# # Reordering of the attention-to-FFN hand-over across the four compute engines, with an earlier final `total`

A Trainium2 kernel in raw Bass, reviewed for correctness before it was run.

## The reference

~~~python
import numpy as np
import jax
import jax.numpy as jnp
def _softmax(x, axis=-1):
    return jax.nn.softmax(x, axis=axis)
def _gelu(x):
    return jax.nn.gelu(x, approximate=True)
def _silu(x):
    return jax.nn.silu(x)
def _sigmoid(x):
    return jax.nn.sigmoid(x)
def _layernorm(x, axis=-1, eps=1e-05):
    m = jnp.mean(x, axis=axis, keepdims=True)
    v = jnp.var(x, axis=axis, keepdims=True)
    return (x - m) / jnp.sqrt(v + eps)
def _scatter_add(tgt, idx, src, axis=0):
    return tgt.at[idx].add(src)
def _segment_sum(src, seg, n):
    return jax.ops.segment_sum(src, seg, n)
kernel_name = 'mk_adaln_d1_jaxref_r8_f70f1d'
def setup_inputs(seed: int=0):
    np.random.seed(seed)
    _w = jnp.asarray
    def _L0_attn_setup():
        import jax, jax.numpy as jnp
        import numpy as np
        EMBED_DIM = 128
        N_HEADS = 16
        HEAD_DIM = EMBED_DIM // N_HEADS
        MAX_REL = 64
        B, S = (4, 128)
        key = jax.random.key(seed)
        ks = jax.random.split(key, 10)
        sc = 1.0 / np.sqrt(EMBED_DIM)
        return {'q': jax.random.normal(ks[0], (B, S, EMBED_DIM), jnp.float32), 'Wq': jax.random.normal(ks[1], (EMBED_DIM, EMBED_DIM), jnp.float32) * sc, 'bq': jax.random.normal(ks[2], (EMBED_DIM,), jnp.float32) * 0.02, 'Wk': jax.random.normal(ks[3], (EMBED_DIM, EMBED_DIM), jnp.float32) * sc, 'bk': jax.random.normal(ks[4], (EMBED_DIM,), jnp.float32) * 0.02, 'Wv': jax.random.normal(ks[5], (EMBED_DIM, EMBED_DIM), jnp.float32) * sc, 'bv': jax.random.normal(ks[6], (EMBED_DIM,), jnp.float32) * 0.02, 'Wo': jax.random.normal(ks[7], (EMBED_DIM, EMBED_DIM), jnp.float32) * sc, 'bo': jax.random.normal(ks[8], (EMBED_DIM,), jnp.float32) * 0.02, 'rel_table': jax.random.normal(ks[9], (2 * MAX_REL + 1, HEAD_DIM), jnp.float32) * 0.02}
    _L0_attn_in = _L0_attn_setup()
    def _L0_ffn_setup():
        import jax, jax.numpy as jnp
        import numpy as np
        EMB, HID, E, TOPK = (128, 512, 8, 2)
        key = jax.random.key(seed)
        ks = jax.random.split(key, 10)
        s = 0.02
        return {'x': jax.random.normal(ks[0], (4, 256, EMB), jnp.float32), 'rw1': s * jax.random.normal(ks[1], (EMB, HID), jnp.float32), 'rb1': jnp.zeros((HID,), jnp.float32), 'rw2': s * jax.random.normal(ks[2], (HID, E), jnp.float32), 'rb2': jnp.zeros((E,), jnp.float32), 'w1': s * jax.random.normal(ks[3], (E, EMB, HID), jnp.float32), 'b1': jnp.zeros((E, HID), jnp.float32), 'w2': s * jax.random.normal(ks[4], (E, HID, EMB), jnp.float32), 'b2': jnp.zeros((E, EMB), jnp.float32)}
    _L0_ffn_in = _L0_ffn_setup()
    _L0_c = _w((lambda *s: np.random.randn(*s).astype(np.float32) * 0.05)(16, 128))
    _L0_wmod = _w((lambda *s: np.random.randn(*s).astype(np.float32) * 0.05)(128, 6 * 128) * 128 ** (-0.5))
    _d = {'L0_attn_q': _L0_attn_in['q'], 'L0_attn_Wq': _L0_attn_in['Wq'], 'L0_attn_bq': _L0_attn_in['bq'], 'L0_attn_Wk': _L0_attn_in['Wk'], 'L0_attn_bk': _L0_attn_in['bk'], 'L0_attn_Wv': _L0_attn_in['Wv'], 'L0_attn_bv': _L0_attn_in['bv'], 'L0_attn_Wo': _L0_attn_in['Wo'], 'L0_attn_bo': _L0_attn_in['bo'], 'L0_attn_rel_table': _L0_attn_in['rel_table'], 'L0_ffn_rw1': _L0_ffn_in['rw1'], 'L0_ffn_rb1': _L0_ffn_in['rb1'], 'L0_ffn_rw2': _L0_ffn_in['rw2'], 'L0_ffn_rb2': _L0_ffn_in['rb2'], 'L0_ffn_w1': _L0_ffn_in['w1'], 'L0_ffn_b1': _L0_ffn_in['b1'], 'L0_ffn_w2': _L0_ffn_in['w2'], 'L0_ffn_b2': _L0_ffn_in['b2'], 'L0_c': _L0_c, 'L0_wmod': _L0_wmod}
    _x0 = _d['L0_attn_q']
    _d['L0_attn_q'] = jax.random.normal(jax.random.fold_in(jax.random.key(seed), 1), (16, 256, 128), dtype=_x0.dtype)
    del _x0
    return _d
def reference(L0_attn_q, L0_attn_Wq, L0_attn_bq, L0_attn_Wk, L0_attn_bk, L0_attn_Wv, L0_attn_bv, L0_attn_Wo, L0_attn_bo, L0_attn_rel_table, L0_ffn_rw1, L0_ffn_rb1, L0_ffn_rw2, L0_ffn_rb2, L0_ffn_w1, L0_ffn_b1, L0_ffn_w2, L0_ffn_b2, L0_c, L0_wmod):
    def _L0_attn_ref(q, Wq, bq, Wk, bk, Wv, bv, Wo, bo, rel_table):
        import jax, jax.numpy as jnp
        import numpy as np
        EMBED_DIM = 128
        N_HEADS = 16
        HEAD_DIM = EMBED_DIM // N_HEADS
        MAX_REL = 64
        B, S = (4, 128)
        b, s, e = q.shape
        h, d = (N_HEADS, HEAD_DIM)
        Q = (q @ Wq + bq).reshape(b, s, h, d).transpose(0, 2, 1, 3)
        K = (q @ Wk + bk).reshape(b, s, h, d).transpose(0, 2, 1, 3)
        V = (q @ Wv + bv).reshape(b, s, h, d).transpose(0, 2, 1, 3)
        scores = jnp.einsum('bhid,bhjd->bhij', Q, K) / jnp.sqrt(jnp.asarray(d, q.dtype))
        pos = jnp.arange(s)
        rel_idx = jnp.clip(pos[None, :] - pos[:, None] + MAX_REL, 0, 2 * MAX_REL)
        rel_emb = rel_table[rel_idx]
        scores = scores + jnp.einsum('bhid,ijd->bhij', Q, rel_emb)
        attn = jax.nn.softmax(scores, axis=-1)
        ctx = jnp.einsum('bhij,bhjd->bhid', attn, V)
        ctx = ctx.transpose(0, 2, 1, 3).reshape(b, s, e)
        return ctx @ Wo + bo
    def _L0_ffn_ref(x, rw1, rb1, rw2, rb2, w1, b1, w2, b2):
        import jax, jax.numpy as jnp
        import numpy as np
        EMB, HID, E, TOPK = (128, 512, 8, 2)
        B, S, D = x.shape
        logits = jax.nn.silu(jnp.einsum('bsd,dh->bsh', x, rw1) + rb1)
        logits = jnp.einsum('bsh,he->bse', logits, rw2) + rb2
        k_logits, k_index = jax.lax.top_k(logits, TOPK)
        k_prob = jax.nn.softmax(k_logits, axis=-1)
        xf = x.reshape(B * S, D)
        k_index_f = k_index.reshape(B * S, TOPK)
        k_prob_f = k_prob.reshape(B * S, TOPK)
        out = jnp.zeros_like(xf)
        for e in range(E):
            we = jnp.sum(jnp.where(k_index_f == e, k_prob_f, 0.0), axis=-1)
            h = jax.nn.silu(xf @ w1[e] + b1[e]) @ w2[e] + b2[e]
            out = out + we[:, None] * h
        return out.reshape(B, S, D)
    x = L0_attn_q
    mod = (_silu(L0_c) @ L0_wmod).reshape(L0_c.shape[0], 6, 1, -1)
    sa, ca, ga, sb, cb, gb = (mod[:, 0], mod[:, 1], mod[:, 2], mod[:, 3], mod[:, 4], mod[:, 5])
    ga = (2 * (ga >= 0) - 1) * jnp.maximum(jnp.abs(ga), 0.25)
    gb = (2 * (gb >= 0) - 1) * jnp.maximum(jnp.abs(gb), 0.25)
    h = _layernorm(x, axis=-1) * (1 + ca) + sa
    x = x + ga * _L0_attn_ref(h, L0_attn_Wq, L0_attn_bq, L0_attn_Wk, L0_attn_bk, L0_attn_Wv, L0_attn_bv, L0_attn_Wo, L0_attn_bo, L0_attn_rel_table)
    h = _layernorm(x, axis=-1) * (1 + cb) + sb
    x = x + gb * _L0_ffn_ref(h, L0_ffn_rw1, L0_ffn_rb1, L0_ffn_rw2, L0_ffn_rb2, L0_ffn_w1, L0_ffn_b1, L0_ffn_w2, L0_ffn_b2)
    return x
_drawn_inputs = setup_inputs
def setup_inputs(seed=0):
    import zlib
    import numpy as np
    out = dict(_drawn_inputs(seed))
    spreads = {'L0_ffn_rb1': (0.0, 0.8),
     'L0_ffn_rb2': (0.0, 0.431),
     'L0_ffn_b1': (0.0, 0.8),
     'L0_ffn_b2': (0.0, 0.482)}
    factors = {'L0_attn_bq': 25.976,
     'L0_attn_bk': 64.0,
     'L0_attn_bv': 8.0,
     'L0_attn_bo': 8.0,
     'L0_attn_rel_table': 8.0,
     'L0_ffn_rw1': 4.614,
     'L0_ffn_rw2': 4.428,
     'L0_ffn_w1': 6.155,
     'L0_ffn_w2': 5.551}
    for name, (base, spread) in spreads.items():
        noise = np.random.default_rng([zlib.crc32(name.encode()), seed]).standard_normal(out[name].shape)
        drawn = base * np.exp(spread * noise) if base else spread * noise
        out[name] = jnp.asarray(drawn.astype(out[name].dtype))
    for name, factor in factors.items():
        out[name] = (out[name] * factor).astype(out[name].dtype)
    return out
~~~

## The kernel before

This version passed the check below.

Parts that the change does not touch are left out, as marked.

~~~python
import concourse.bass as bass
from concourse import mybir
from contextlib import ExitStack
B, S, E = 16, 256, 128
H, D = 16, 8
REL = 64
HID, EXP = 512, 8
EPS = 1e-5
TT = B * S // 128
JB = S // 128
FP = mybir.dt.float32
FR = mybir.dt.float32r
U32 = mybir.dt.uint32
ALU = mybir.AluOpType
ACT = mybir.ActivationFunctionType
AX = mybir.AxisListType
def rep(ap, axis, n):
    shape = list(ap.shape)
    shape.insert(axis, n)
    return ap.unsqueeze(axis).broadcast_to(shape)
HG = H // 4
PAIRS = H // 2
STEPS = B * PAIRS
AHEAD = 6
SLOTS = 8
STAGES = 4
RINGS = 4
RW = 3 * REL
PITCH = 320
BASES = (2 * REL - 1, 0)
COLS = (0, S - RW)
FIRST = slice(0, 4)
REST = slice(4, TT)
LATE = B - 2
SENDS = {b: (b - 5,) for b in range(5, B - 1)}
SENDS[B - 1] = B - 6, B - 5
START = 7
M_SLOTS = ((("q23", 1),), (("k01", 1),), (("k23", 1),), (("logits", -3), ("v", 1)),
           (("y", -1), ("nh", 2)), (("u01", -2),), (("u23", -2),), (("q01", 2),))
X_SLOTS = ((), (("rank", -4),), (("turn", -2),), (("tally", 1 - B),), (("rows", -3),), (("back", -2),), (("t", -1),), ())
W_SLOTS = ((2, (1,)), (3, (0,)), (3, (1,)), None, (0, (0, 1)), (1, (0,)), (1, (1,)), (2, (0,)))
BY_ACT = ("y", "nh", "back")
M_LAST = (("logits", B - 3), ("y", B - 1), ("u01", B - 2), ("u23", B - 2), ("logits", B - 2), ("u01", B - 1),
          ("u23", B - 1), ("logits", B - 1))
X_LAST = (("turn", B - 2), ("rows", B - 3), ("t", B - 1), ("back", B - 2), ("rank", B - 3), ("turn", B - 1),
          ("rows", B - 2), ("back", B - 1), ("rows", B - 1), ("rank", B - 1))
M_OF, X_OF = {}, {}
M_DONE, X_DONE = {}, {}
M_FULL, X_FULL, M_TAKEN, X_TAKEN = {}, {}, {}, {}
def list_jobs(of, done, slots, last, filled, taken):
    full = dve = act = 0
    for b in range(B):
        for p in range(PAIRS):
            jobs = [(name, b + shift) for name, shift in slots[p]
                    if 0 <= b + shift < B and (name != "rank" or (b + shift) % 2)
                    and (name != "tally" or b == B - 1)]
            done[b, p] = full, dve, act
            if jobs:
                of[b, p] = jobs
                full += 1
                by_act = sum(name in BY_ACT for name, _ in jobs)
                act += by_act
                dve += len(jobs) - by_act
# ... lines 64 to 71 left out
list_jobs(M_OF, M_DONE, M_SLOTS, M_LAST, M_FULL, M_TAKEN)
list_jobs(X_OF, X_DONE, X_SLOTS, X_LAST, X_FULL, X_TAKEN)
def so_far(done, b, p):
    n = PAIRS * b + p + 1
    at = n // PAIRS, n % PAIRS
    return done[at] if at in done else done["end"]
CT = 512
CHUNKS = B * S // CT
CK = CT // 128
EARLY = slice(0, 2 * CK)
LATER = slice(2 * CK, TT)
HK = HID // 128
TOKENS = B * S
ET = 384
EK = ET // 128
MOST = -(-TOKENS // ET)
AREA = TOKENS + ET
ROW = E + 1
JOBS = (2 * TOKENS + EXP * (ET - 1)) // ET
UNUSED = EXP * AREA
KNOWN = 12
FULL = -(-(2 * S * KNOWN - EXP * (ET - 1)) // ET)
HELD = 10
PARTS = 2 * HK
DEEP = 4
AHEAD_PARTS = PARTS * (FULL - 1) + 1
SOONER = PARTS + 21
NO_ROW = 2 * TOKENS
def program(nc, q, Wq, bq, Wk, bk, Wv, bv, Wo, bo, rel, rw1, rb1, rw2, rb2, w1, b1, w2, b2, c,
            wmod, out):
    x_v = q.rearrange("b (n p) e -> p (b n) e", p=128)
    out_v = out.rearrange("b (n p) e -> p (b n) e", p=128)
    with ExitStack() as ctx:
        def sb(name, shape, dt=FP):
            return ctx.enter_context(nc.sbuf_tensor(name, shape, dt))
        X = sb("X", [128, TT, E])
        ident = sb("ident", [128, 128])
        modT = sb("modT", [128, 6, B])
        mv = sb("mv", [128, TT, 2])
        rstd = sb("rstd", [128, TT])
        rw1_s = sb("rw1_s", [128, HID])
        rw2_s = sb("rw2_s", [128, HK, 128])
        rb1T = sb("rb1T", [128, HK])
        rb2T = sb("rb2T", [128, 1])
        b1T = sb("b1T", [128, EXP, HK])
        b2T = sb("b2T", [128, EXP])
        rows = sb("rows", [128, 2, RINGS, 2, ROW])
        slot_u = sb("slot_u", [128, 2, TT], U32)
        earlier = sb("earlier", [128, TT + 1, EXP])
        ones = sb("ones", [128, 128])
        p2 = sb("p2", [128, TT])
        firstrow = sb("firstrow", [128, JOBS], U32)
        expert = sb("expert", [128, JOBS], U32)
        fill = sb("fill", [128, EK, ROW])
        slots_d = nc.dram_tensor("slots_d", (UNUSED + ET, ROW), FP, kind="Internal").ap()
        filled = ctx.enter_context(nc.semaphore("filled"))
        sent = [ctx.enter_context(nc.semaphore(f"sent{k}")) for k in range(RINGS)]
# ... lines 129 to 134 left out
        pairs_d = nc.dram_tensor("pairs_d", (EXP, 2, 128, 2, HID), FP, kind="Internal").ap()
        block = ctx.enter_context(nc.Block(no_gpsimd_drain=True))
        def sm(name):
            return ctx.enter_context(nc.semaphore(name))
        planned = sm("planned")
        attention(nc, block, sm, planned, x_v, X, ident, modT, mv, rstd, Wq, bq, Wk, bk, Wv, bv, Wo, bo, rel, c, wmod,
                  ahead, rw1_s, rb1T, rw2_s, rb2T, w1, w2, pairs_d, rows, slot_u, earlier, ones,
                  slots_d, sent, p2, firstrow, expert, fill, filled, b1T, b2T, out_v)
def past(engine, semaphore, count):
# ... lines 144 to 149 left out
def attention(nc, block, sm, planned, x_v, X, ident, modT, mv, rstd, Wq, bq, Wk, bk, Wv, bv, Wo, bo, rel, c, wmod,
              ahead, rw1_s, rb1T, rw2_s, rb2T, w1, w2, pairs_d, rows, slot_u, earlier, ones,
              slots_d, sent, p2, firstrow, expert, fill, filled, b1T, b2T, out_v):
    ctx = ExitStack()
    with ctx:
        def t(name, shape, dt=FP):
            return ctx.enter_context(nc.sbuf_tensor(name, shape, dt))
        dist_d = nc.dram_tensor("dist_d", (SLOTS, 2, 2, 128, PITCH), FP, kind="Internal").ap()
# ... lines 158 to 183 left out
        Tst = t("Tst", [128, 2, RW], FR)
        stats = t("stats", [128, TT, 6])
        tmp = t("tmp", [128, TT])
        nrm = t("nrm", [128, 2, E])
        hT = t("hT", [128, S])
# ... lines 189 to 209 left out
        logitT = t("logitT", [128, S])
        logit = t("logit", [128, TT, EXP])
        ahead_of = t("ahead_of", [128, 4, EXP, EXP])
        least = t("least", [128, EXP, EXP])
        place = t("place", [128, 4, EXP])
        places = t("places", [128, 2])
        chosen = t("chosen", [128, 2, TT, EXP])
        both = t("both", [128, 4, EXP])
        slot_c = t("slot_c", [128, 2, 4, EXP])
        slot_f = t("slot_f", [128, 2, 4])
        vals = t("vals", [128, 2, TT, EXP])
        v12 = t("v12", [128, 2, TT])
        token = t("token", [128, 2, TT])
        lower = t("lower", [128, 128])
        steps = t("steps", [128, EXP, MOST])
        until = t("until", [128, EXP, EXP])
        total = t("total", [128, EXP])
        cnt = t("cnt", [128, EXP])
        cnt_u = t("cnt_u", [128, EXP], U32)
# ... lines 229 to 240 left out
        def early(name, shape, dt=FP):
            return attention_tiles.enter_context(nc.sbuf_tensor(name, shape, dt))
# ... lines 243 to 248 left out
        NS = early("NS", [128, 2, 2, 2, S])
        P = early("P", [128, 2, 2, 2, S])
        V = early("V", [128, 2, JB, HG, 4, HG, D])
        PT = early("PT", [128, 2, 4, 2 * S])
        attention_tiles.close()
        results_d = nc.dram_tensor("results_d", (2 * TOKENS, E), FP, kind="Internal").ap()
        with ExitStack() as weight_tiles:
            wUp = weight_tiles.enter_context(nc.sbuf_tensor("wUp", [128, DEEP, 2, HID], FR))
            wDown = weight_tiles.enter_context(nc.sbuf_tensor("wDown", [128, DEEP, 2, HID], FR))
        y1 = t("y1", [128, TT, E])
        y2 = t("y2", [128, TT, E])
        x = t("x", [128, DEEP, EK, ROW])
        xH = t("xH", [128, 2, ET], FR)
        xL = t("xL", [128, 2, ET], FR)
        F = t("F", [128, HK, ET])
        yE = t("yE", [128, 2, ET])
        FH = t("FH", [128, 2, HK, ET], FR)
        FL = t("FL", [128, 2, HK, ET], FR)
        y = t("y", [128, HELD, EK, E])
        row_u = t("row_u", [128, JOBS, EK], U32)
        p1 = t("p1", [128, TT])
        gbR = t("gbR", [B, E])
        def pt(name, shape):
            return ctx.enter_context(nc.psum_tensor(name, shape, FP))
# ... lines 273 to 303 left out
        m_full, m_dve, m_act, x_full, x_dve, x_act = (
            sm("m_full"), sm("m_dve"), sm("m_act"), sm("x_full"), sm("x_dve"), sm("x_act"))
        halved, squashed, measured, norm2_done, mix_done, mix_late, choice, slot_link, slotted, moved = (
            sm("halved"), sm("squashed"), sm("measured"), sm("norm2_done"), sm("mix_done"),
            sm("mix_late"), sm("choice"), sm("slot_link"), sm("slotted"), sm("moved"))
# ... lines 309 to 330 left out
        W_DMAS = 1 + 4 + 4 + 1
# ... lines 332 to 451 left out
        def _(pool):
# ... lines 453 to 465 left out
            def stack(b, par, i):
# ... lines 467 to 470 left out
                then(pool.tensor_tensor(part[:], xqk[:, i, :, :], rep(low[:], 1, 2).broadcast_to([128, 2, S]),
                                        ALU.mult))
                pool.tensor_tensor(dst[:, par, at, :], xqk[:, i, :, :], part[:].bitcast(FP), ALU.subtract)\
                    .then_inc(stack_done, 1)
            def normalise(b):
                at = slice(2 * b, 2 * b + 2)
                then(pool.tensor_tensor(nrm[:], X[:, at, :], mv[:, at, 0:1].broadcast_to([128, 2, E]), ALU.subtract))
                pool.tensor_tensor(nrm[:], nrm[:], rep(rstd[:, at], 2, E), ALU.mult).then_inc(nrm_done, 1)
            def split_piece(n):
# ... lines 480 to 482 left out
                pool.wait_ge(pair_high, n + 1)
                pool.tensor_tensor(pair[:, 1, :], raw[:], pair[:, 0, :].bitcast(FP), ALU.subtract)\
                    .then_inc(pair_done, 1)
            pool.wait_ge(taken, 1)
# ... lines 487 to 497 left out
            pool.affine_select(out=lower[:], in_=ones[:], compare_op=ALU.is_gt, fill=0.0, base=0,
                               pattern=[[1, 128]], channel_multiplier=-1)
            pool.iota(earlier[:, 0, :], [[AREA // 128, EXP]], base=0, channel_multiplier=0,
                      allow_small_or_imprecise_dtypes=True)
            pool.iota(steps[:], [[0, EXP], [ET, MOST]], base=0, channel_multiplier=0,
# ... lines 503 to 513 left out
            def widen(b):
                pool.wait_ge(linv_done, b + 1)
                past(pool, ctx_full, b)
                pool.tensor_copy(linvD[:].rearrange("p q a g d -> p (q a g) d"),
                                 rep(linv[:].rearrange("p q a g -> p (q a g)"), 2, D)).then_inc(linv_wide, 1)
            def normalise_again(r):
                at = slice(2 * r, 2 * r + 2)
                pool.wait_ge(measured, 2 * r + 2)
                past(pool, x_full, X_FULL["turn", r - 1] if r > 0 else 0)
                then(pool.tensor_scalar(var2[:], mv2[:, :, 1], EPS, None, ALU.add))
                then(pool.tensor_tensor(rstd2[:], var2[:], power[:], ALU.pow))
# ... lines 525 to 527 left out
                then(pool.tensor_tensor(rstd2[:], rstd2[:], tmp2[:], ALU.mult))
                then(pool.tensor_tensor(n2[:], X[:, at, :], mv2[:, :, 0:1].broadcast_to([128, 2, E]), ALU.subtract))
                pool.tensor_tensor(n2[:], n2[:], rep(rstd2[:], 2, E), ALU.mult).then_inc(norm2_done, 1)
            def mix(r, half):
# ... lines 532 to 534 left out
            def fill_rows(r):
                pool.wait_ge(x_act, X_TAKEN["back", r][1])
                pool.tensor_copy(rows[:, 1, r % RINGS, :, 0:E], rows[:, 0, r % RINGS, :, 0:E])
                pool.tensor_copy(rows[:, :, r % RINGS, :, E:ROW].rearrange("p j k a -> p j (k a)"),
                                 token[:, :, 2 * r:2 * r + 2]).then_inc(moved, 1)
            def send(r):
                pool.wait_ge(slotted, r // 2 + 1)
                pool.wait_ge(moved, r + 1)
                for j in range(2):
                    for k in range(2):
                        n = 2 * r + k
                        pool.indirect_dma_start(
                            out=slots_d,
                            out_offset=bass.IndirectOffsetOnAxis(ap=slot_u[:, j, n:n + 1], axis=0),
                            in_=rows[:, j, r % RINGS, k, :], in_offset=None).then_inc(sent[r % RINGS], 16)
            def send_result(j):
                pool.wait_ge(y_rows, j + 1)
# ... lines 552 to 557 left out
            for b in range(B):
                live = b < B - 1
                if b > 1:
                    normalise_again(b - 2)
                if b > 0:
                    widen(b - 1)
# ... lines 564 to 579 left out
                        pool.wait_ge(m_full, so_far(M_DONE, b - 1, 4)[0])
                    normalise(b + 2)
                if live:
                    pool.wait_ge(m_dve, so_far(M_DONE, b, 1)[1])
                    stack(b + 1, (b + 1) % 2, 2)
                for r in SENDS.get(b, ()):
                    send(r)
                if live:
                    pool.wait_ge(m_dve, so_far(M_DONE, b, 2)[1])
                    stack(b + 1, (b + 1) % 2, 3)
                split_piece(b)
                if b > 1:
                    fill_rows(b - 2)
                if b > 1:
                    mix(b - 2, 0)
            normalise_again(B - 2)
            widen(B - 1)
            mix(B - 3, 1)
            fill_rows(B - 2)
            normalise_again(B - 1)
            send(B - 4)
            send(B - 3)
            fill_rows(B - 1)
            send(B - 2)
            send(B - 1)
            for j in range(JOBS):
                send_result(j)
            for c in range(CHUNKS):
                at = slice(CK * c, CK * c + CK)
                pool.wait_ge(gated, c + 1)
                pool.tensor_tensor(y2[:, at, :], y2[:, at, :], X[:, at, :], ALU.add).then_inc(added, 1)
        @block.scalar
        def _(act):
            act.dma_start(relA[:], rel[0:128, :]).then_inc(rel_in, 16)
            for k, w in enumerate((Wq, Wk)):
                act.dma_start(Wqk_in[:, k, :], w).then_inc(qk_in, 16)
            act.wait_ge(c_in, 16)
            act.activation(c_e[:], c_s[:], ACT.Exp, scale=-1.0).then_inc(c_done, 1)
# ... lines 618 to 665 left out
            def sums(b):
                act.wait_ge(ctx_full, b + 1)
                past(act, ctx_done, b)
                act.activation(lrow[:], psO[:, S:2 * S], ACT.Copy).then_inc(lrow_done, 1)
            def back(r, src):
                past(act, sent[r % RINGS], 64 * (r // RINGS))
                act.activation(rows[:, 0, r % RINGS, :, 0:E], src, ACT.Copy).then_inc(x_act, 1)
            def step(b, p):
                at = before(b, p)
# ... lines 675 to 683 left out
                for name, of in X_OF.get((b, p), ()):
                    if name in BY_ACT:
                        act.wait_ge(x_full, X_DONE[b, p][0] + 1)
                        act.wait_ge(dist_out, min(PAIRS * b + p + AHEAD + 1, STEPS))
                        back(of, spare)
                if p in (6, 7) and b > 1:
                    squash(b - 2, p - 6)
# ... lines 691 to 728 left out
                        split_x(j + 1)
                    if k > 0:
                        split_f(j, k - 1)
                elif k == HK and j < JOBS:
                    split_f(j, HK - 1)
                elif k == HK + 1 and j >= 2:
                    rows_out(j - 2)
            def parts(first, last):
                for n in range(first, last):
                    part(n // PARTS, n % PARTS)
            for b in range(B):
                if b == 1:
                    act.wait_ge(taken, 3)
                for p in range(PAIRS):
                    step(b, p)
            gather(B - 1, PAIRS - 1)
            sums(B - 1)
            split_x(0)
            parts(0, 2)
            act.wait_ge(m_full, M_FULL["y", B - 1])
            take("y", B - 1, banks[1])
            parts(2, 3)
            parts(3, 4)
            squash(B - 2, 0)
            squash(B - 2, 1)
            act.wait_ge(x_full, X_FULL["back", B - 2])
            back(B - 2, area)
            parts(4, 10)
            parts(10, 12)
            squash(B - 1, 0)
            squash(B - 1, 1)
            parts(12, 16)
            act.wait_ge(x_full, X_FULL["back", B - 1])
            back(B - 1, area)
            parts(16, 17)
            parts(17, 18)
            parts(18, 21)
            parts(21, SOONER)
            pad(act, range(EXP // 2, EXP))
            parts(SOONER, AHEAD_PARTS)
            act.wait_ge(gates_turned, 1)
            act.activation(gbR[:], psM[0:B, 0:E], ACT.Copy).then_inc(gates_out, 1)
            parts(AHEAD_PARTS, PARTS * (JOBS + 2))
            act.wait_ge(probs, 1)
            act.activation(p2[:], p2[:], ACT.Exp).then_inc(probs, 1)
            act.wait_ge(probs, 5)
            for c in range(CHUNKS):
                weighted_part(c)
        @block.tensor
        def _(pe):
            pe.wait_ge(ident_done, 2)
            pe.wait_ge(rel_rows, 2)
            pe.transpose(psT[:, 0, 0:128], relR[:].rearrange("r a s d -> r (a s d)"), ident[:])
            pe.transpose(psT[:, 0, 128:129], relRb[:].rearrange("r a s d -> r (a s d)"),
                         ident[0:1, 0:1]).then_inc(rel_turned, 1)
            pe.wait_ge(c_done, 3)
# ... lines 785 to 800 left out
            def project(name, b, bank, half=0):
# ... lines 802 to 812 left out
                elif name in ("u01", "u23"):
                    pe.wait_ge(x_dve, X_TAKEN["turn", b][0])
                    if b == 0:
                        pe.wait_ge(halved, 1)
# ... lines 817 to 836 left out
            def extra(name, r, spare):
                if name == "turn":
                    pe.wait_ge(norm2_done, r + 1)
                    for k in range(2):
                        mm = pe.transpose(spare[:, k, :], n2[:, k, :], ident[:])
                elif name == "back":
                    for k in range(2):
                        mm = pe.transpose(spare[:, k, :], h2T[:, 128 * k:128 * k + 128], ident[:])
# ... lines 845 to 848 left out
                elif name == "tally":
                    pe.wait_ge(totalled, 1)
                    mm = pe.matmul(spare[:, 0, 0:EXP], ones[:], total[:], start=True, stop=True)
                elif name == "rows":
                    pe.wait_ge(m_dve, M_TAKEN["logits", r][0])
                    for k in range(2):
                        mm = pe.transpose(spare[:, k, :], logitT[:, 128 * k:128 * k + 128], ident[:])
                else:
                    m = r // 2
                    pe.wait_ge(choice, 9 * m + 9)
                    pe.matmul(spare[:, 0, 0:4 * EXP], lower[:], both[:].rearrange("p k e -> p (k e)"),
                              start=True, stop=False)
                    mm = pe.matmul(spare[:, 0, 0:4 * EXP], ones[:],
                                   earlier[:, 4 * m:4 * m + 4, :].rearrange("p k e -> p (k e)"),
                                   start=False, stop=True)
                mm.then_inc(x_full, 1)
# ... lines 865 to 878 left out
            def scores(b, p, of=None, at_step=None):
# ... lines 880 to 900 left out
                if of:
                    mm.then_inc(dist_done, 1)
            def turn(b, p):
                s = PAIRS * b + p
                for h in range(2):
# ... lines 906 to 952 left out
            def step(b, p):
                if (b, p) > (0, 0):
                    turn(*before(b, p))
                later, after = shifted(b, p, AHEAD), shifted(b, p, 1)
                for name, of in X_OF.get((b, p), ()):
# ... lines 958 to 1025 left out
            def parts(first, last):
                for n in range(first, last):
                    part(n // PARTS, n % PARTS)
            def closing(n):
                if n < 2:
# ... lines 1031 to 1036 left out
                    past(pe, m_act, M_TAKEN[M_LAST[n - 2]][1])
                project(*M_LAST[n], banks[n % 2]).then_inc(m_full, 1)
            def closing_extra(n):
                dve_done, act_done = X_TAKEN[X_LAST[n - 1]] if n else X_DONE["end"][1:]
                past(pe, dist_out, STEPS)
                past(pe, x_dve, dve_done)
                past(pe, x_act, act_done)
                extra(*X_LAST[n], area)
            for b in range(B):
                for p in range(PAIRS):
                    step(b, p)
            turn(B - 1, PAIRS - 1)
            weigh(B - 1, 2, (1,))
            closing_extra(0)
            weigh(B - 1, 3, (0, 1))
            closing(0)
            spread_l(B - 1)
            turn_x(0)
            parts(0, 2)
            closing(1)
            closing_extra(1)
            parts(2, 3)
            closing(2)
            closing(3)
            closing_extra(2)
            parts(3, 4)
            closing_extra(3)
            parts(4, 10)
            closing(4)
            closing_extra(4)
            parts(10, 12)
            closing_extra(5)
            closing_extra(6)
            closing(5)
            closing(6)
            parts(12, 16)
            closing_extra(7)
            parts(16, 17)
            closing(7)
            closing_extra(8)
            parts(17, 18)
            parts(18, 21)
            closing_extra(9)
            parts(21, SOONER)
            pe.wait_ge(totalled, 2)
            pe.matmul(psM[:, 0:EXP], ones[:], total[:], start=True, stop=True).then_inc(counted, 1)
            parts(SOONER, AHEAD_PARTS)
            pe.wait_ge(planned, 2)
            pe.transpose(psM[0:B, 0:E], modT[:, 5, :], ident[:]).then_inc(gates_turned, 1)
            parts(AHEAD_PARTS, PARTS * (JOBS + 2))
            pe.wait_ge(gates_out, 1)
            pe.wait_ge(silu, HK * JOBS)
            pe.wait_ge(y_biased, JOBS)
            for b in range(B):
                mm = pe.matmul(gate(b, 1)[:, 0, :], ident[0:B, b:b + 1].broadcast_to([B, 128]), gbR[:],
                               start=True, stop=True)
                if b % 4 == 3:
                    mm.then_inc(gates_wide, 1)
        @block.vector
        def _(dve):
            linked = {"n": 0}
            def then(i):
# ... lines 1099 to 1122 left out
            dve.tensor_scalar(Tf[:, 0, REL - 1:RW], relT[:], relT[:, last:last + 1], -1.0,
                              ALU.subtract, ALU.mult)
            then(dve.tensor_scalar(Tf[:, 1, 0:last + 1], relT[:], relT[:, 0:1], -1.0,
                                   ALU.subtract, ALU.mult))
            dve.tensor_copy(Tf[:, 0, 0:REL - 1], Tf[:, 0, REL - 1:REL].broadcast_to([128, REL - 1]))
            then(dve.tensor_copy(Tf[:, 1, last + 1:RW],
# ... lines 1129 to 1132 left out
            then(dve.tensor_scalar(Tm[:], Tf[:], lowK[:, 0:1], None, ALU.mult))
            dve.tensor_tensor(Tst[:], Tf[:], Tm[:].bitcast(FP), ALU.subtract).then_inc(table_done, 1)
            dve.wait_ge(mod_full, 1)
            then(dve.tensor_copy(modT[:].rearrange("p k b -> p (k b)"), psS[:, 1, 0:6 * B]))
# ... lines 1137 to 1142 left out
            for k in range(2):
                i = dve.tensor_scalar(nrm[:, k, :], X[:, k, :], mv[:, k, 0:1], rstd[:, k:k + 1],
                                      ALU.subtract, ALU.mult)
            i.then_inc(nrm_done, 1)
            def take(name, b, bank, half=0):
# ... lines 1148 to 1172 left out
            def take_extra(name, r, spare):
                if name == "turn":
                    i = dve.tensor_scalar(h2T[:].rearrange("p (k s) -> p k s", k=2), spare,
                                          modT[:, 4, r:r + 1], modT[:, 3, r:r + 1], ALU.mult, ALU.add)
                elif name == "t":
                    i = dve.tensor_tensor(X[:, 2 * r:2 * r + 2, :], spare, X[:, 2 * r:2 * r + 2, :], ALU.add)
                elif name == "rank":
                    m = r // 2
                    dve.wait_ge(choice, 9 * m + 9)
                    i = dve.tensor_tensor(slot_c[:], chosen[:, :, 4 * m:4 * m + 4, :],
                                          rep(spare[:, 0, 0:4 * EXP].rearrange("p (k e) -> p k e", k=4), 1, 2),
# ... lines 1184 to 1222 left out
            for n in range(AHEAD):
                put_out(n, (psD, psS)[n % 2])
            then(moments(18, TT))
            for n in range(REST.start, TT):
                i = dve.bn_aggr(mv[:, n, :], stats[:, n, :])
            then(i)
# ... lines 1229 to 1264 left out
            def choose(m, n):
                dve.wait_ge(choice, 9 * m + n)
                at = slice(4 * m, 4 * m + 4)
                if n == 0:
                    dve.wait_ge(x_dve, X_TAKEN["rows", 2 * m + 1][0])
                    i = dve.tensor_tensor(ahead_of[:], rep(logit[:, at, :], 2, EXP), rep(logit[:, at, :], 3, EXP),
                                          ALU.subtract)
                elif n == 1:
                    i = dve.tensor_tensor(ahead_of[:], ahead_of[:], rep(least[:], 1, 4), ALU.is_ge)
# ... lines 1274 to 1280 left out
                else:
                    k = n - 5
                    i = dve.tensor_tensor(earlier[:, 4 * m + k + 1, :], earlier[:, 4 * m + k, :], both[:, k, :],
                                          ALU.add)
                i.then_inc(choice, 1)
            def moments_again(r):
                dve.wait_ge(x_dve, X_TAKEN["t", r][0])
# ... lines 1288 to 1296 left out
            def slots(m, n):
                if n == 0:
                    dve.wait_ge(x_dve, X_TAKEN["rank", 2 * m + 1][0])
                    dve.tensor_reduce(slot_f[:], slot_c[:], AX.X, ALU.add).then_inc(slot_link, 1)
                else:
# ... lines 1302 to 1351 left out
            def split_x(j):
                dve.wait_ge(x_high, j + 1)
                past(dve, up, HK * (j - 1))
                dve.tensor_copy(row_u[:, j, :], x[:, j % DEEP, :, E:ROW].rearrange("p k a -> p (k a)"))\
                    .then_inc(rows_known, 1)
                dve.tensor_tensor(xL[:, j % 2, :], psX[:, 0:ET], xH[:, j % 2, :].bitcast(FP), ALU.subtract)\
                    .then_inc(x_low, 1)
            def split_f(j, k):
                dve.wait_ge(high, HK * j + k + 1)
                if k == 0:
                    past(dve, down, j - 1)
                dve.tensor_tensor(FL[:, j % 2, k, :], F[:, k, :], FH[:, j % 2, k, :].bitcast(FP), ALU.subtract)\
                    .then_inc(low, 1)
            def add_bias(j):
# ... lines 1366 to 1377 left out
            def parts(first, last):
                for n in range(first, last):
                    part(n // PARTS, n % PARTS)
            def take_closing(n):
                name, r = M_LAST[n]
                dve.wait_ge(m_full, M_FULL[name, r])
                take(name, r, banks[n % 2]).then_inc(m_dve, 1)
            def take_closing_extra(n):
                name, r = X_LAST[n]
                dve.wait_ge(x_full, X_FULL[name, r])
                take_extra(name, r, area)
# ... lines 1389 to 1401 left out
            def plan_full(n):
                at = slice(0, FULL)
                if n == 0:
                    dve.wait_ge(x_dve, so_far(X_DONE, B - 1, 3)[1])
                    then(dve.tensor_tensor(more[:], rep(cnt[:], 2, MOST), steps[:], ALU.is_ge))
                    then(dve.tensor_reduce(whole[:], more[:], AX.X, ALU.add))
                elif n == 1:
                    jobs(at, whole, whole[:])
                elif n == 2:
                    then(dve.tensor_tensor(first_f[:, at], jobno[:, at], first_f[:, at], ALU.subtract))
                    place_jobs(at)
                    dve.tensor_copy(expert[:, at], ex[:, at])
                    dve.tensor_copy(firstrow[:, at], first_f[:, at]).then_inc(planned, 1)
                else:
                    dve.memset(used[:, EXP:EXP + 1], 0.0)
                    then(dve.tensor_tensor(cum[:], cum[:], whole[:], ALU.subtract))
                    then(dve.tensor_scalar(cum[:], cum[:], -1.0, float(FULL), ALU.mult, ALU.add))
                    then(dve.scalar_tensor_tensor(out=used[:, 0:EXP], in0=cum[:], scalar=0.0, in1=whole[:],
                                                  op0=ALU.max, op1=ALU.min))
            def plan_rest():
                at, n = slice(FULL, JOBS), JOBS - FULL
                dve.wait_ge(choice, 9 * B // 2)
                dve.tensor_tensor(total[:], earlier[:, TT, :], earlier[:, 0, :], ALU.subtract).then_inc(totalled, 1)
                dve.wait_ge(counted, 1)
                dve.tensor_copy(cnt_u[:], psM[:, 0:EXP]).then_inc(table, 1)
                then(dve.tensor_copy(cnt[:], psM[:, 0:EXP]))
                then(dve.tensor_tensor(more[:], rep(cnt[:], 2, MOST), steps[:], ALU.is_gt))
                then(dve.tensor_reduce(ntile[:], more[:], AX.X, ALU.add))
                dve.tensor_tensor(whole[:], ntile[:], used[:, 1:EXP + 1], ALU.subtract)
                then(dve.tensor_tensor(ntile[:], ntile[:], used[:, 0:EXP], ALU.subtract))
                jobs(at, ntile, whole[:])
                then(dve.scalar_tensor_tensor(out=first_f[:, 0:n], in0=jobno[:, 0:n], scalar=used[:, 0:1],
                                              in1=first_f[:, 0:n], op0=ALU.add, op1=ALU.subtract))
                place_jobs(at)
                dve.tensor_scalar(ex[:, 0:n], ex[:, 0:n], float(EXP - 1), None, ALU.min)
                then(dve.tensor_scalar(first_f[:, 0:n], first_f[:, 0:n], float(UNUSED), None, ALU.min))
                dve.tensor_copy(expert[:, at], ex[:, 0:n])
                dve.tensor_copy(firstrow[:, at], first_f[:, 0:n]).then_inc(planned, 1)
            for b in range(B):
                for p in range(PAIRS):
                    step(b, p)
                    if (b, p) == (B - 1, 1):
                        dve.wait_ge(choice, 9 * KNOWN // 2)
                        dve.tensor_tensor(total[:], earlier[:, 2 * KNOWN, :], earlier[:, 0, :], ALU.subtract)\
                            .then_inc(totalled, 1)
                    elif b == B - 1 and p >= 4:
                        plan_full(p - 4)
            inverses(B - 1)
            take_closing_extra(0)
            take_closing(0)
            context(B - 1)
            split_x(0)
            parts(0, 2)
            take_closing_extra(1)
            parts(2, 3)
            take_closing(2)
            take_closing(3)
            take_closing_extra(2)
            moments_again(B - 1)
            variance(B - 1)
            parts(3, 4)
            mix(B - 2, 0)
            mix(B - 2, 1)
            for n in range(9):
                choose(B // 2 - 2, n)
            parts(4, 10)
            take_closing(4)
            take_closing_extra(4)
            slots(B // 2 - 2, 0)
            slots(B // 2 - 2, 1)
            parts(10, 12)
            take_closing_extra(5)
            take_closing_extra(6)
            take_closing(5)
            take_closing(6)
            parts(12, 16)
            mix(B - 1, 0)
            mix(B - 1, 1)
            parts(16, 17)
            take_closing(7)
            take_closing_extra(8)
            parts(17, 18)
            for n in range(9):
                choose(B // 2 - 1, n)
            parts(18, 21)
            take_closing_extra(9)
            slots(B // 2 - 1, 0)
            slots(B // 2 - 1, 1)
            parts(21, SOONER)
            plan_rest()
            parts(SOONER, PARTS * (JOBS + 2))
            then(dve.tensor_tensor(vals[:], chosen[:], rep(logit[:], 1, 2), ALU.mult))
            then(dve.tensor_reduce(v12[:], vals[:], AX.X, ALU.add))
            dve.tensor_tensor(p2[:], v12[:, 1, :], v12[:, 0, :], ALU.subtract).then_inc(probs, 1)
            dve.wait_ge(probs, 2)
            dve.tensor_scalar(p1[:], p2[:], 1.0, None, ALU.add).then_inc(probs, 1)
            dve.wait_ge(probs, 3)
            dve.reciprocal(p1[:], p1[:]).then_inc(probs, 1)
            dve.wait_ge(probs, 4)
            dve.tensor_tensor(p2[:], p2[:], p1[:], ALU.mult).then_inc(probs, 1)
            dve.wait_ge(probs, 5)
            for c in range(CHUNKS):
                at = slice(CK * c, CK * c + CK)
                dve.wait_ge(weighted, c + 1)
                for k in range(CK):
                    n = CK * c + k
                    i = dve.scalar_tensor_tensor(out=y2[:, n, :], in0=y2[:, n, :], scalar=p2[:, n:n + 1],
# ... lines 1509 to 1530 left out
_INS = ['L0_attn_q', 'L0_attn_Wq', 'L0_attn_bq', 'L0_attn_Wk', 'L0_attn_bk', 'L0_attn_Wv',
# ... lines 1532 to 1534 left out
_OUTS = [((16, 256, 128), 'float32')]
def kernel(**inputs):
# ... lines 1537 to 1542 left out
    for name in _INS:
        a = _np.ascontiguousarray(inputs[name])
        arrays[f"in_{name}_dram"] = a
        args.append(nc.dram_tensor(f"in_{name}_dram", a.shape, _mybir.dt.from_np(a.dtype), kind="ExternalInput").ap())
    for i, (shape, dtype) in enumerate(_OUTS):
        dt = _mybir.dt.from_np(_np.dtype(dtype))
        args.append(nc.dram_tensor(f"out_{i}_dram", shape, dt, kind="ExternalOutput").ap())
# ... lines 1550 to 1553 left out
~~~

## The change

The tail of the attention phase is overlapped with the first expert jobs, and this version re-times that overlap. Each engine now has its own interleaving of the closing projections and transposes with the job parts, in place of common cut points. The last `turn` moves ahead of the `rank` of batch pair B-3, and Pool normalises the last batch before filling rows. The final `total` is formed directly after the last `choose`, and the counting matmul and the rest of the plan now stand after part 33 (`SOONER = 34`).

~~~diff
--- before.py
+++ after.py
@@ -41,9 +41,9 @@
 W_SLOTS = ((2, (1,)), (3, (0,)), (3, (1,)), None, (0, (0, 1)), (1, (0,)), (1, (1,)), (2, (0,)))
 BY_ACT = ("y", "nh", "back")
 M_LAST = (("logits", B - 3), ("y", B - 1), ("u01", B - 2), ("u23", B - 2), ("logits", B - 2), ("u01", B - 1),
           ("u23", B - 1), ("logits", B - 1))
-X_LAST = (("turn", B - 2), ("rows", B - 3), ("t", B - 1), ("back", B - 2), ("rank", B - 3), ("turn", B - 1),
+X_LAST = (("turn", B - 2), ("rows", B - 3), ("t", B - 1), ("back", B - 2), ("turn", B - 1), ("rank", B - 3),
           ("rows", B - 2), ("back", B - 1), ("rows", B - 1), ("rank", B - 1))
 M_OF, X_OF = {}, {}
 M_DONE, X_DONE = {}, {}
 M_FULL, X_FULL, M_TAKEN, X_TAKEN = {}, {}, {}, {}
@@ -94,9 +94,9 @@
 HELD = 10
 PARTS = 2 * HK
 DEEP = 4
 AHEAD_PARTS = PARTS * (FULL - 1) + 1
-SOONER = PARTS + 21
+SOONER = 34
 NO_ROW = 2 * TOKENS
 def program(nc, q, Wq, bq, Wk, bk, Wv, bv, Wo, bo, rel, rw1, rb1, rw2, rb2, w1, b1, w2, b2, c,
             wmod, out):
     x_v = q.rearrange("b (n p) e -> p (b n) e", p=128)
@@ -594,10 +594,10 @@
                     mix(b - 2, 0)
             normalise_again(B - 2)
             widen(B - 1)
             mix(B - 3, 1)
+            normalise_again(B - 1)
             fill_rows(B - 2)
-            normalise_again(B - 1)
             send(B - 4)
             send(B - 3)
             fill_rows(B - 1)
             send(B - 2)
@@ -743,28 +743,22 @@
                     step(b, p)
             gather(B - 1, PAIRS - 1)
             sums(B - 1)
             split_x(0)
-            parts(0, 2)
             act.wait_ge(m_full, M_FULL["y", B - 1])
             take("y", B - 1, banks[1])
-            parts(2, 3)
-            parts(3, 4)
+            parts(0, 2)
             squash(B - 2, 0)
             squash(B - 2, 1)
+            parts(2, 8)
             act.wait_ge(x_full, X_FULL["back", B - 2])
             back(B - 2, area)
-            parts(4, 10)
-            parts(10, 12)
+            parts(8, 14)
             squash(B - 1, 0)
             squash(B - 1, 1)
-            parts(12, 16)
             act.wait_ge(x_full, X_FULL["back", B - 1])
             back(B - 1, area)
-            parts(16, 17)
-            parts(17, 18)
-            parts(18, 21)
-            parts(21, SOONER)
+            parts(14, SOONER)
             pad(act, range(EXP // 2, EXP))
             parts(SOONER, AHEAD_PARTS)
             act.wait_ge(gates_turned, 1)
             act.activation(gbR[:], psM[0:B, 0:E], ACT.Copy).then_inc(gates_out, 1)
@@ -1051,34 +1045,34 @@
             weigh(B - 1, 3, (0, 1))
             closing(0)
             spread_l(B - 1)
             turn_x(0)
-            parts(0, 2)
             closing(1)
             closing_extra(1)
-            parts(2, 3)
             closing(2)
+            parts(0, 2)
             closing(3)
             closing_extra(2)
-            parts(3, 4)
+            parts(2, 8)
             closing_extra(3)
-            parts(4, 10)
+            parts(8, 10)
             closing(4)
             closing_extra(4)
             parts(10, 12)
             closing_extra(5)
-            closing_extra(6)
+            parts(12, 13)
             closing(5)
             closing(6)
-            parts(12, 16)
+            closing_extra(6)
+            parts(13, 20)
             closing_extra(7)
-            parts(16, 17)
+            parts(20, 22)
             closing(7)
+            parts(22, 24)
             closing_extra(8)
-            parts(17, 18)
-            parts(18, 21)
+            parts(24, 29)
             closing_extra(9)
-            parts(21, SOONER)
+            parts(29, SOONER)
             pe.wait_ge(totalled, 2)
             pe.matmul(psM[:, 0:EXP], ones[:], total[:], start=True, stop=True).then_inc(counted, 1)
             parts(SOONER, AHEAD_PARTS)
             pe.wait_ge(planned, 2)
@@ -1419,10 +1413,8 @@
                     then(dve.scalar_tensor_tensor(out=used[:, 0:EXP], in0=cum[:], scalar=0.0, in1=whole[:],
                                                   op0=ALU.max, op1=ALU.min))
             def plan_rest():
                 at, n = slice(FULL, JOBS), JOBS - FULL
-                dve.wait_ge(choice, 9 * B // 2)
-                dve.tensor_tensor(total[:], earlier[:, TT, :], earlier[:, 0, :], ALU.subtract).then_inc(totalled, 1)
                 dve.wait_ge(counted, 1)
                 dve.tensor_copy(cnt_u[:], psM[:, 0:EXP]).then_inc(table, 1)
                 then(dve.tensor_copy(cnt[:], psM[:, 0:EXP]))
                 then(dve.tensor_tensor(more[:], rep(cnt[:], 2, MOST), steps[:], ALU.is_gt))
@@ -1450,45 +1442,45 @@
             take_closing_extra(0)
             take_closing(0)
             context(B - 1)
             split_x(0)
-            parts(0, 2)
             take_closing_extra(1)
-            parts(2, 3)
             take_closing(2)
             take_closing(3)
             take_closing_extra(2)
             moments_again(B - 1)
             variance(B - 1)
-            parts(3, 4)
+            parts(0, 2)
             mix(B - 2, 0)
             mix(B - 2, 1)
             for n in range(9):
                 choose(B // 2 - 2, n)
-            parts(4, 10)
             take_closing(4)
             take_closing_extra(4)
+            parts(2, 5)
+            take_closing_extra(5)
             slots(B // 2 - 2, 0)
             slots(B // 2 - 2, 1)
-            parts(10, 12)
-            take_closing_extra(5)
-            take_closing_extra(6)
+            parts(5, 10)
             take_closing(5)
             take_closing(6)
-            parts(12, 16)
+            take_closing_extra(6)
+            parts(10, 12)
             mix(B - 1, 0)
             mix(B - 1, 1)
-            parts(16, 17)
+            parts(12, 13)
             take_closing(7)
+            parts(13, 18)
             take_closing_extra(8)
-            parts(17, 18)
             for n in range(9):
                 choose(B // 2 - 1, n)
-            parts(18, 21)
+            dve.wait_ge(choice, 9 * B // 2)
+            dve.tensor_tensor(total[:], earlier[:, TT, :], earlier[:, 0, :], ALU.subtract).then_inc(totalled, 1)
+            parts(18, 20)
             take_closing_extra(9)
             slots(B // 2 - 1, 0)
             slots(B // 2 - 1, 1)
-            parts(21, SOONER)
+            parts(20, SOONER)
             plan_rest()
             parts(SOONER, PARTS * (JOBS + 2))
             then(dve.tensor_tensor(vals[:], chosen[:], rep(logit[:], 1, 2), ALU.mult))
             then(dve.tensor_reduce(v12[:], vals[:], AX.X, ALU.add))
~~~

## The check

The check is the build for the chip, then a run in the instruction-level simulator with its race detector on. The run must end, and the outputs must be finite and agree with the reference within bounds. The ways it can end:

A. it passes
B. a data race: two accesses to the same memory (SBUF, PSUM or DRAM) that nothing orders, a PSUM bank conflict among them
C. a semaphore race: a wait that different increments can meet, or an increment or clear that is not ordered with a wait and can change what the wait sees
D. deadlock or hang: instructions wait on each other for ever, whether the build finds the cycle, the simulator stops, or the run times out
E. NaN or inf turns up in an output or on the way
F. wrong values: finite, but they differ from the reference by more than the check allows
G. a read of memory that was never written or still holds another tile's data, or an access out of bounds
H. the build refuses the kernel: no space, an operand or instruction that the hardware rules do not allow, or a check of the builder such as low-precision accumulation
I. the chip stops the program with an error

## The review, before the run

**Closing lists.** `X_LAST` now runs turn 14, rows 13, t 15, back 14, turn 15, rank 13, rows 14, back 15, rows 15, rank 15. PE issues extras 0..9 in that order. DVE takes 0, 1, 2, 4, 5, 6, 8, 9 and ACT takes 3 and 7. `list_jobs` receives the same list, so `X_FULL` and `X_TAKEN` should follow it. The M order is unchanged. Safe.

**h2T, logitT, both.** DVE overwrites `h2T` at turn 15. PE issues that turn after u01/u23 14 and back 14, so its `x_full` count covers those reads. `logitT` is rewritten by closings 4 and 7, each after DVE has taken the preceding rows transpose. `both` is rewritten by `choose(7)` after rank 13 is taken. Safe.

**Pool.** `normalise_again(B - 1)` waits on `measured` and on `X_FULL["turn", B - 2]`; both come before anything Pool now delays. `moved` and `sent` keep their order. Safe.

**Early total.** `choice` reaches 72 = 9·B/2 before the wait. `totalled` reaches 2 before DVE takes rank 15, so the wait for `totalled` no longer orders the count matmul into `psM` after that read. This is harmless if `psM` is one of `banks`, because closings 6 and 7 are taken before the last `choose`. It is a bank conflict only if `area` lies in `psM`. The `past(pe, dist_out, STEPS)` in `closing_extra` suggests `area` belongs to the distance banks instead.

**First half of the parts.** Part n is job n//8, step n%8. Visible ACT code runs `split_f(j, k - 1)` at step k, and `split_f(j, HK - 1)` at step 4. PE's up projections therefore most likely sit at steps 0..3 and its down projections at 4..7. The old common cut points agree: DVE and PE both stopped at 12 before further closings.
- ACT finishes parts 2..7 before waiting for back 14, and PE issues that extra after its own part 7. Fine.
- PE parts 8 and 9 precede closing 4 while DVE has run only parts 0 and 1. This needs DVE's `split_x(1)` at step 0 or 1. That is plausible but hidden.

**Second half: the place deserving least trust.** ACT runs `parts(8, 14)`, both `squash(B - 1, ...)`, then waits for `X_FULL["back", B - 1]`. Only afterwards does it run `parts(14, SOONER)`. PE issues that back as `closing_extra(7)`, after `parts(13, 20)`.
- PE parts 16..19 are the four up projections of job 2, numbers 8..11 overall.
- At its wait ACT has drained only jobs 0 and 1, so `silu` is 8. `split_f(2, 0)` is ACT part 17, behind the wait.
- Each up result is 384 fp32 wide, one 2 KiB bank. With U banks, projection n needs `silu >= n - U + 1`.
- With U = 2, part 18 needs 9. With U = 3, part 19 needs 9. Only U = 4 gets through.
- PSUM has 8 banks per partition (the Trainium skill, "PSUM — Partial Sum Buffer"). Two `banks` and `area` leave five for psX, up, down and the turned results, so U = 4 is very unlikely.

PE would then wait for ACT's `silu` while ACT waits for PE's back transpose. In the old order both engines stood at part 16 for this exchange. Now PE has moved to 20 and ACT back to 14.

A second cycle is possible. PE parts 20 and 21 precede closing 7, while DVE takes closing 7 having run only parts up to 12. If `add_bias(0)` sits at DVE part 13 or later, and PE part 20 or 21 needs `y_biased`, those two also block.

What could save it is a PE part order that alternates up and down. Then only projections 8 and 9 of job 2 fall before part 20. Old DVE part 11 would have to differ from ACT's pattern for that to have passed.

**Numerics, shapes.** No arithmetic changes; only order and `SOONER` move. `plan_rest` still waits on `counted`.

Chances: A 22%, B 6%, C 2%, D 66%, E 0.5%, F 1.5%, G 1%, H 0.5%, I 0.5%.

Forecast: D

## The result

The version deadlocked.

~~~text
DeadlockException: Deadlock detected!
simulate(): machine quiescent with 20 timeline(s) still parked — deadlock:
  core 0 I-12901: parked on DeviceAcquire { device: Engine { engine: PE, component: WAIT_STAGE }, role: OTHER, parts: DeviceParts { mask: 65535, mode: 0 } }
  core 0 I-12901: parked on SemWait { wait: SyncWait { sync_type: semaphore, id: 240, ant_name: Some("silu"), wait_mode: sem_ge_imm, wait_value: Some(9), wait_reg: None }, receive_overhead_ns: 29 }
  core 0 I-12902: parked on DeviceAcquire { device: Engine { engine: PE, component: WAIT_STAGE }, role: OTHER, parts: DeviceParts { mask: 65535, mode: 0 } }
  core 0 I-12903: parked on DeviceAcquire { device: Engine { engine: PE, component: WAIT_STAGE }, role: OTHER, parts: DeviceParts { mask: 65535, mode: 0 } }
  core 0 I-12905: parked on DeviceAcquire { device: Engine { engine: PE, component: WAIT_STAGE }, role: OTHER, parts: DeviceParts { mask: 65535, mode: 0 } }
  core 0 I-12906: parked on DeviceAcquire { device: Engine { engine: PE, component: WAIT_STAGE }, role: OTHER, parts: DeviceParts { mask: 65535, mode: 0 } }
  core 0 I-12907: parked on DeviceAcquire { device: Engine { engine: PE, component: WAIT_STAGE }, role: OTHER, parts: DeviceParts { mask: 65535, mode: 0 } }
  core 0 I-12910: parked on DeviceAcquire { device: Engine { engine: PE, component: WAIT_STAGE }, role: OTHER, parts: DeviceParts { mask: 65535, mode: 0 } }
  core 0 I-16713: parked on SemWait { wait: SyncWait { sync_type: semaphore, id: 160, ant_name: Some("m_full"), wait_mode: sem_ge_imm, wait_value: Some(127), wait_reg: None }, receive_overhead_ns: 7 }
  core 0 I-16716: parked on DeviceAcquire { device: Engine { engine: DVE, component: WAIT_STAGE }, role: OTHER, parts: DeviceParts { mask: 65535, mode: 0 } }
  core 0 I-17718: parked on SemWait { wait: SyncWait { sync_type: semaphore, id: 239, ant_name: Some("up"), wait_mode: sem_ge_imm, wait_value: Some(12), wait_reg: None }, receive_overhead_ns: 0 }
  core 0 I-3679: parked on SemWait { wait: SyncWait { sync_type: semaphore, id: 165, ant_name: Some("x_act"), wait_mode: sem_ge_imm, wait_value: Some(16), wait_reg: None }, receive_overhead_ns: 35 }
  core 0 I-3680: parked on DeviceAcquire { device: Engine { engine: Pool, component: WAIT_STAGE }, role: OTHER, parts: DeviceParts { mask: 65535, mode: 0 } }
  core 0 I-3682: parked on DeviceAcquire { device: Engine { engine: Pool, component: WAIT_STAGE }, role: OTHER, parts: DeviceParts { mask: 65535, mode: 0 } }
[cut]
~~~

## The repair

A later version passed the same check. Against the failing version:

~~~diff
--- before.py
+++ after.py
@@ -1057,27 +1057,27 @@
             parts(8, 10)
             closing(4)
             closing_extra(4)
             parts(10, 12)
             closing_extra(5)
             parts(12, 13)
             closing(5)
             closing(6)
             closing_extra(6)
-            parts(13, 20)
+            parts(13, 16)
             closing_extra(7)
-            parts(20, 22)
+            parts(16, 20)
             closing(7)
-            parts(22, 24)
+            parts(20, 24)
             closing_extra(8)
-            parts(24, 29)
+            parts(24, 28)
             closing_extra(9)
-            parts(29, SOONER)
+            parts(28, SOONER)
             pe.wait_ge(totalled, 2)
             pe.matmul(psM[:, 0:EXP], ones[:], total[:], start=True, stop=True).then_inc(counted, 1)
             parts(SOONER, AHEAD_PARTS)
             pe.wait_ge(planned, 2)
             pe.transpose(psM[0:B, 0:E], modT[:, 5, :], ident[:]).then_inc(gates_turned, 1)
             parts(AHEAD_PARTS, PARTS * (JOBS + 2))
             pe.wait_ge(gates_out, 1)
             pe.wait_ge(silu, HK * JOBS)
             pe.wait_ge(y_biased, JOBS)
~~~

## Why

The cause is on the tensor engine: `parts(13, 20)` now stands in front of `closing_extra(7)`. `X_LAST[7]` is `("back", B - 1)`, so PE must finish parts 13 to 19 before it issues the last `back` transpose.

The scalar engine holds the other side. Its code order is `parts(8, 14)`, two `squash(B - 1, ...)` calls, `act.wait_ge(x_full, X_FULL["back", B - 1])`, `back(B - 1, area)`, then `parts(14, SOONER)`. `parts` maps part n to job n // 8 and step n % 8, so part 17 is job 2, step 1. The printed line `split_f(j, k - 1)` makes that `split_f(2, 0)`. It stands behind the wait for the last `back`.

`silu` ends at `HK * JOBS`, which is four per job. Jobs 0 and 1 give 8, so the ninth increment belongs to the first piece of job 2. Its line is left out. DVE's `split_f` waits for `high`, so ACT's `split_f` most likely raises `high`, and the step before it, ACT's part 16, would raise `silu`. Both parts stand behind the wait.

PE is parked on `silu` >= 9. The wait's line is left out too, but it fits an up projection of job 2 that reuses a PSUM bank. Such projections fall in parts 16 to 19 if PE's steps match the scalar engine's.

So PE, before `closing_extra(7)`, waits for a `silu` that ACT raises after `back(B - 1, area)`. ACT, before that `back`, waits for the transpose that PE issues after part 19.

The other visible entries agree:

- **Pool** waits for `x_act` >= 16. The main loop has 14 `back` jobs (shift -2, trips 2 to 15) and `X_LAST` adds two, so 16 is the last one. `fill_rows(B - 1)` waits for it, so ACT has not done that `back`.
- **DVE** waits for `m_full` >= 127. `M_SLOTS` gives 15·3 + 16·2 + 14·3 = 119 and `M_LAST` adds 8, so 127 is `closing(7)`. PE issues it after part 21. DVE is a victim here.
- **A further instruction** waits for `up` >= 12, which is four per job over three jobs. PE therefore had not completed job 2's up projections. If those stand in parts 16 to 19, PE was before part 20, and so before `closing_extra(7)`.

Both counts assume the left-out lines of `list_jobs` count `M_LAST` and `X_LAST` one each. No entry shown is identified as ACT's; its own is probably in the cut part of the message.

The version before had both engines at part 16 for this exchange: `parts(12, 16)`, then the last `back`. Moving ACT's cut back to 14 is not needed for the fault. A cut at 16 would still leave parts 16 and 17 behind the wait.

In the repair, `parts(13, 16)`, `closing_extra(7)`, `parts(16, 20)` break the cycle. The transpose now precedes every part of job 2 on PE, so ACT can go on to its parts of job 2. This is a cure of the order, and no wait was weakened.

Two other moves lie further along PE's order than the stop: parts 20 and 21 go behind `closing(7)`, and part 28 goes behind `closing_extra(9)`. DVE takes `closing(7)` after its part 12 and extra 9 after its part 19, so either move may remove a later cycle. The failing run never got that far, and no run with the `closing_extra(7)` move alone is shown.

The early `total`, `SOONER = 34`, the `X_LAST` swap and Pool's new order are unchanged in the repaired version, so none of them had to be undone to remove this stop.

## On a chip

A chip would hang as well, since each engine's program order puts its wait ahead of the work the other needs. The Trainium skill page "Debugging Trainium Hangs" names an unsatisfiable set of semaphore waits as a cause of hangs. No chip run is shown.

## The review in hindsight

The review named the cause and chose the right letter. The deciding step was: "At its wait ACT has drained only jobs 0 and 1, so `silu` is 8. `split_f(2, 0)` is ACT part 17, behind the wait." It set that against PE's `parts(13, 20)` in front of `closing_extra(7)`, and predicted a wait for 9. The tool shows PE parked on exactly that value.

Which projection blocks rested on a guess at the bank count, and the review said so by trying U = 2, 3 and 4. The run does not settle which part it was.

The review stated both moves correctly: "Now PE has moved to 20 and ACT back to 14." Of the two, PE's move is enough, because ACT stopping at 16 would also leave parts 16 and 17 behind the wait, and the repair leaves ACT at 14. The second cycle, over parts 20 and 21 and `closing(7)`, stays open. DVE is indeed parked at that closing, but the run stopped before PE reached those parts.

## What to carry to other kernels

When interleavings of a shared pipeline are re-timed separately per engine, write down for each exchange how far each engine has gone when it waits. Then check that the producer, before it signals, needs nothing that the waiting engine does only afterwards. Moving work ahead of a signal on the producer can close a cycle even if the consumer's order is sound. Count the semaphore at the consumer's stop, here 8 `silu` after two jobs, and compare it with what the producer asks for before signalling, here 9.
